# A change to a kernel

A Trainium2 kernel in raw Bass. Each change is traced through the code before it is run; then its result is given, and at the end why.

## The inputs

The reference program's inputs, by name, type and shape:

~~~text
L0_attn_target: float32 [1, 2048, 128]
L0_attn_w_qkv: float32 [128, 384]
L0_attn_w_proj: float32 [128, 128]
L0_attn_b_proj: float32 [128]
L0_attn_ln_gamma: float32 [128]
L0_attn_ln_beta: float32 [128]
L0_ffn_cn_w1: float32 [128, 128]
L0_ffn_cn_b1: float32 [128]
L0_ffn_cn_w2: float32 [128, 64]
L0_ffn_cn_b2: float32 [64]
L0_ffn_cn_w3: float32 [64, 32]
L0_ffn_cn_b3: float32 [32]
L0_ffn_cn_w4: float32 [32, 1]
L0_ffn_cn_b4: float32 [1]
L0_ffn_gc_w1: float32 [128, 64]
L0_ffn_gc_b1: float32 [64]
L0_ffn_gc_w2: float32 [64, 32]
L0_ffn_gc_b2: float32 [32]
L0_ffn_gc_w3: float32 [32, 1]
L0_ffn_gc_b3: float32 [1]
L0_ffn_adaptive_range: float32 [1]
L1_attn_w_qkv: float32 [128, 384]
L1_attn_b_qkv: float32 [384]
L1_attn_a_q: float32 [8, 16]
L1_attn_b_q: float32 [16, 8]
L1_attn_a_v: float32 [8, 16]
L1_attn_b_v: float32 [16, 8]
L1_attn_w_proj: float32 [128, 128]
L1_attn_b_proj: float32 [128]
L1_ffn_router: float32 [128, 8]
L1_ffn_experts_gate: float32 [8, 128, 64]
L1_ffn_experts_up: float32 [8, 128, 64]
L1_ffn_experts_down: float32 [8, 64, 128]
L1_ffn_shared_gate: float32 [128, 128]
L1_ffn_shared_up: float32 [128, 128]
L1_ffn_shared_down: float32 [128, 128]
~~~

## The kernel

This version passes the check below. Parts that the changes do not touch are left out, as marked.

~~~python
import itertools
import math
import numpy as np
import concourse.bass as bass
from concourse import mybir
from contextlib import ExitStack
fp32 = mybir.dt.float32
bf16 = mybir.dt.bfloat16
ALU = mybir.AluOpType
ACT = mybir.ActivationFunctionType
AX = mybir.AxisListType
P = 128
N = 2048
CW = 512
NC = N // CW
TW = 128
NT = N // TW
TPC = CW // TW
# ... lines 19 to 22 left out
HEADS = 16
HD = P // HEADS
# ... lines 25 to 29 left out
HALF = 64
# ... lines 31 to 34 left out
SUB = HALF // HEADS
VC, VW = 32, 16
HALF_CW = CW // 2
TWO_ONES = float(np.array([0x3F803F80], np.uint32).view(np.float32)[0])
EXPERTS = 8
ED = 64
GROUPS = EXPERTS // 2 + 1
def chunk(t, c):
    return t[:, c * CW:(c + 1) * CW]
def tile(t, i):
    return t[:, i * TW:(i + 1) * TW]
class Names:
    def __init__(self, nc, stack, prefix):
        self.nc, self.stack, self.prefix = nc, stack, prefix
    def sem(self, name):
        return self.stack.enter_context(self.nc.semaphore(f"{self.prefix}_{name}"))
    def sb(self, name, shape, dt):
        return self.stack.enter_context(self.nc.sbuf_tensor(f"{self.prefix}_{name}", shape, dt))
    def dram(self, name, shape, dt):
        return self.nc.dram_tensor(f"{self.prefix}_{name}", shape, dt, kind="Internal").ap()
class Constants:
    EARLY = ("cn_w1", "cn_w2", "cn_w3", "cn_w4", "gc_w1", "gc_w2", "gc_w3", "cn_b1", "cn_b2", "cn_b3", "cn_b4",
             "gc_b1", "gc_b2", "gc_b3", "arange")
    LORA = ("aqT", "bq", "avT", "bv", "wqT1", "wvT1", "bq1", "bv1", "wproj1", "bproj1")
    LATE = ("wqkv0", "wproj0", "bproj0", "gamma", "beta", "wqkv1", "bk1", "router", "s_gate", "s_up", "s_down")
    def __init__(self, nc, n, dram, k):
        self.nc, self.dram, self.k = nc, dram, k
        for name in self.EARLY + self.LORA + self.LATE:
            k[name] = n.sb(name, list(dram[name].shape), fp32)
# ... lines 64 to 70 stand in the diff
        k["sign"] = n.sb("sign", [P, 1], fp32)
        k["ident"] = n.sb("ident", [P, P], fp32)
# ... lines 73 to 87 left out
        k["wl"] = {name: n.sb("wl" + name, [P, P], fp32) for name in "qv"}
        k["bias_q"], k["bias_v"], k["bias_o"] = (n.sb(name, [P, 1], fp32) for name in ("bias_q", "bias_v", "bias_o"))
# ... lines 90 to 96 stand in the diff
            sp.dma_start(chunk(k["x"], c), chunk(dram["x"], c)).then_inc(self.x_in[c], 16)
        for name in self.EARLY:
            sp.dma_start(k[name][:, :], dram[name]).then_inc(self.early_in, 16)
        for name in self.LORA:
# ... lines 101 to 107 left out
    def sp_halves(self, sp):
        k = self.k
        sp.wait_ge(self.made, self.IDENT_MADE)
# ... lines 111 to 113 left out
                    sp.dma_start(k[half][HALF * j:HALF * j + HALF, h, :], k[whole][HALF * h:HALF * h + HALF, -TW:])\
                        .then_inc(self.late_in, 16)
# ... lines 116 to 122 stand in the diff
        nc.vector.memset(k["max_ones"][:, :], 0.0)
        nc.vector.memset(k["var_of"][:, :, :], 0.0).then_inc(self.filled, 1)
# ... lines 125 to 130 left out
        dve.wait_ge(self.filled, 4)
        nc.vector.memset(k["v_op"][:, :, :, HD:HD + 1], 1.0).then_inc(self.filled, 1)
# ... lines 133 to 138 stand in the diff
        pool.memset(k["id32"][:, :], 0.0)
        pool.memset(k["mask_q"][:, :], 0.0)
# ... lines 141 to 146 stand in the diff
                           base=0, pattern=[[-1, P]], channel_multiplier=1)
        pool.affine_select(out=k["identb"][:, :], in_=k["identb"][:, :], compare_op=ALU.not_equal, fill=1.0,
                           base=0, pattern=[[-1, P]], channel_multiplier=1)
        pool.affine_select(out=k["mask_q"][:, TW:], in_=k["mask_q"][:, TW:], compare_op=ALU.is_ge, fill=MASK,
                           base=0, pattern=[[-1, TW]], channel_multiplier=1)
        pool.affine_select(out=k["id32"][:, :], in_=k["id32"][:, :], compare_op=ALU.not_equal, fill=1.0,
                           base=0, pattern=[[-1, 32]], channel_multiplier=1).then_inc(made, 1)
        for b in range(1, 4):
            pool.wait_ge(made, 2 + b)
            pool.affine_select(out=k["id32"][:, :], in_=k["id32"][:, :], compare_op=ALU.not_equal, fill=1.0,
                               base=-32 * b, pattern=[[-1, 32]], channel_multiplier=1).then_inc(made, 1)
        pool.memset(k["q_all"][:, :, :].bitcast(fp32), 0.0).then_inc(cleared, 1)
        pool.memset(k["k_all"][:, :, :].bitcast(fp32), 0.0).then_inc(cleared, 1)
        pool.wait_ge(made, 6)
        rows = k["id32"][:, :].rearrange("p (a j d) -> p a j d", a=2, j=2)
        for w, firsts in enumerate((Q_ROWS, K_ROWS)):
            for p, starts in firsts.items():
                for r in starts:
                    out = k["select"][:, w, p, :, :].rearrange("p a (j r) -> p a j r", j=2)[:, :, :, r:r + HD]
                    pool.tensor_copy(out, rows).then_inc(made, 1)
        pool.wait_ge(made, self.SELECT_MADE)
# ... lines 168 to 174 left out
        pool.affine_select(out=k["spread"][:, :, :, :], in_=k["spread"][:, :, :, :], compare_op=ALU.is_equal,
                           fill=0.0, base=0, pattern=[[-1, SUB], [-SUB, HEADS], [0, HD]], channel_multiplier=1)
        pool.affine_select(out=k["pick"][:, :, :, :], in_=k["pick"][:, :, :, :], compare_op=ALU.is_equal,
                           fill=0.0, base=0, pattern=[[-2, EXPERTS // 2], [-1, 2], [0, ED]],
                           channel_multiplier=1).then_inc(cleared, 1)
        for part in (1, 2):
            pool.wait_ge(cleared, 5 + part)
            pool.affine_select(out=k["pick"][:, :, :, :], in_=k["pick"][:, :, :, :], compare_op=ALU.not_equal,
                               fill=1.0, base=-EXPERTS * part, pattern=[[-2, EXPERTS // 2], [-1, 2], [0, ED]],
                               channel_multiplier=1).then_inc(cleared, 1)
    SELECT_MADE, ROWS_CLEARED, ALL_CLEARED = 18, 4, 8
class Norm:
# ... lines 187 to 200 stand in the diff
        mm.then_inc(self.var_ready, 1)
    def pe_spread(self, pe, i, c, bank):
        pe.wait_ge(self.inverted, NC * i + c + 1)
        for u in range(TPC):
# ... lines 205 to 213 stand in the diff
        cen = chunk(self.k["cen"], c)
        self.nc.vector.tensor_tensor(chunk(self.k["sq"], c), cen, cen, ALU.mult).then_inc(self.squared, 1)
# ... lines 216 to 218 left out
    def dve_norm(self, dve, i, c, dst, bank):
        dve.wait_ge(self.spread, NC * i + c + 1)
        self.nc.vector.tensor_tensor(chunk(dst, c), chunk(self.k["cen"], c), self.ps[:, bank, :], ALU.mult)\
            .then_inc(self.out, 1)
    def dve_affine(self, dve, i, c, add_to, bank, done):
        dve.wait_ge(self.spread, NC * i + c + 1)
        cen = chunk(self.k["cen"], c)
        self.nc.vector.scalar_tensor_tensor(out=cen, in0=cen, scalar=self.k["gamma"][:, 0:1], in1=self.ps[:, bank, :],
                                            op0=ALU.mult, op1=ALU.mult).then_inc(self.out, 1)
# ... lines 228 to 236 stand in the diff
            .then_inc(self.std_ready, 1)
class Coupled:
    SUMS, GLOBAL, LORA = 7, 7, 6
    def __init__(self, nc, n, ps, k, norm, ln, x_done, earlier):
        first = earlier is None
        self.nc, self.ps, self.k, self.norm, self.ln, self.x_done, self.first = nc, ps, k, norm, ln, x_done, first
        self.xn, self.x = k["xn"], k["x"]
        self.h1, self.h2, self.h3 = k["h1"], k["h2"], k["h3"]
        self.th, self.base, self.step, self.turned = k["th"], k["base"], k["step"], k["turned"]
# ... lines 246 to 249 left out
        if earlier is None:
            self.summed, self.halves = n.sem("summed"), n.sem("halves")
            self.g_mm, self.g_act, self.scal = n.sem("g_mm"), n.sem("g_act"), n.sem("scal")
            self.w1_done, self.h1_ready, self.w2_done = n.sem("w1_done"), n.sem("h1_ready"), n.sem("w2_done")
            self.h2_ready, self.w3_done, self.h3_ready = n.sem("h2_ready"), n.sem("w3_done"), n.sem("h3_ready")
            self.w4_done, self.th_ready = n.sem("w4_done"), n.sem("th_ready")
            self.turned_in = [n.sem(f"turned_in{c}") for c in range(NC)]
            self.base_ready, self.step_ready, self.updated = n.sem("base_ready"), n.sem("step_ready"), n.sem("updated")
# ... lines 258 to 264 left out
        self.use = 0 if earlier is None else 1
        self.start, self.end = CYCLES * self.use, CYCLES * self.use + CYCLES
        if first:
            self.bd_mm, self.bd_ready = n.sem("bd_mm"), n.sem("bd_ready")
            self.w_mm, self.bias_ready = n.sem("w_mm"), n.sem("bias_ready")
# ... lines 270 to 275 left out
    def pe(self, pe, begun):
        ps, k, xn = self.ps, self.k, self.xn
# ... lines 278 to 296 left out
        if self.first:
            pe.wait_ge(k["constants"].early_in, Constants.EARLY_IN)
        for s in range(self.start, self.end):
# ... lines 300 to 305 left out
            if s > self.start:
                w1(s, 2)
                w2(s, 0)
                w1(s, 3)
                w3(s, 0)
                w2(s, 1)
                w4(s, 0)
                w3(s, 1)
                w4(s, 1)
                if self.first and s == self.start + 1:
                    pe.wait_ge(self.bd_ready, 2)
                    for b, (name, _, _, w_t) in enumerate(lora_parts):
                        pe.matmul(ps[:, self.LORA, 2 * P + P * b:2 * P + P * b + P], k[w_t][:, :], k["bd"][name][:, :],
                                  start=True, stop=True, skip_group_check=True)
                        pe.matmul(ps[:, self.LORA, b:b + 1], k["bd"][name][:, :], k["b" + name + "1"][:, :],
                                  start=True, stop=True, skip_group_check=True).then_inc(self.w_mm, 1)
# ... lines 322 to 325 left out
            for c in range(NC):
                mm = pe.matmul(ps[0:H2, self.GLOBAL, 0:1], k["gc_w1"][:, :], self.total[:, c:c + 1],
                               start=(c == 0), stop=(c == NC - 1))
            mm.then_inc(self.g_mm, 1)
            w3(s, 0)
            pe.wait_ge(self.g_act, 3 * self.use + 1)
            pe.matmul(ps[0:H3, self.GLOBAL, 1:2], k["gc_w2"][:, :], self.g1[:, :], start=True, stop=True,
                      skip_group_check=True).then_inc(self.g_mm, 1)
            w1(s, 3)
            pe.wait_ge(self.g_act, 3 * self.use + 2)
            pe.matmul(ps[:, self.GLOBAL, 2:3], k["gc_w3"][:, :], self.g2[:, :], start=True, stop=True,
                      skip_group_check=True).then_inc(self.g_mm, 1)
# ... lines 338 to 341 left out
            if self.first:
                pe.wait_ge(k["constants"].lora_in, Constants.LORA_IN)
                pe.wait_ge(k["constants"].made, Constants.IDENT_MADE)
                for b, (name, a_t, b_m, _) in enumerate(lora_parts):
                    for u in range(2):
                        mm = pe.matmul(ps[:, self.LORA, P * b:P * b + P], k[a_t][:, u, :], k[b_m][:, u, :],
                                       start=(u == 0), stop=(u == 1))
                    mm.then_inc(self.bd_mm, 1)
        if self.first:
            pe.wait_ge(self.bias_ready, 2)
            pe.matmul(ps[:, self.LORA, 2:3], k["wproj1"][:, :], k["bias_v"][:, :], start=True, stop=True,
                      skip_group_check=True).then_inc(self.w_mm, 1)
    def sp(self, sp):
        for s in range(self.start, self.end):
            for c in range(NC):
                if s > self.start:
# ... lines 358 to 363 left out
    def act(self, act):
        nc, ps, k = self.nc, self.ps, self.k
# ... lines 366 to 383 left out
        if self.first:
            act.wait_ge(k["constants"].early_in, Constants.EARLY_IN)
# ... lines 386 to 430 left out
    def dve_update(self, dve, s, c):
# ... lines 432 to 437 left out
        nc.vector.tensor_tensor(chunk(self.xn, c), chunk(self.base, c), chunk(self.step, c), ALU.add).then_inc(self.updated, 1)
# ... lines 439 to 443 left out
        nc, ps, k = self.nc, self.ps, self.k
# ... lines 445 to 451 left out
        nc, ps, k = self.nc, self.ps, self.k
# ... lines 453 to 457 left out
    def dve_bias(self, dve):
        dve.wait_ge(self.w_mm, 3)
        self.nc.vector.tensor_tensor(self.k["bias_o"][:, :], self.ps[:, self.LORA, 2:3], self.k["bproj1"][:, :], ALU.add)\
            .then_inc(self.bias_ready, 1)
    def dve(self, dve):
        nc, ps, k = self.nc, self.ps, self.k
# ... lines 464 to 494 left out
class Experts:
    def __init__(self, nc, n, ps, k, norm, ln, next_ln):
        self.nc, self.ps, self.k, self.norm, self.ln, self.next_ln = nc, ps, k, norm, ln, next_ln
        self.xn, self.x = k["xn"], k["x"]
        self.routed, self.lg_ready, self.chain, self.exped = n.sem("routed"), n.sem("lg_ready"), n.sem("chain"), n.sem("exped")
        self.parted, self.turned, self.coef_ready = n.sem("parted"), n.sem("turned"), n.sem("coef_ready")
        self.gate_done, self.up_done, self.silued = n.sem("gate_done"), n.sem("up_done"), n.sem("silued")
        self.gated, self.bc_done, self.hid_ready = n.sem("gated"), n.sem("bc_done"), n.sem("hid_ready")
        self.down_done, self.added = n.sem("down_done"), n.sem("added")
        self.steps = [(c, GROUPS - 1) for c in range(NC)] + [(c, g) for c in range(NC) for g in range(GROUPS - 1)]
        self.links = 0
    BC, TURN, DOWN = 4, 5, 6
# ... lines 507 to 509 left out
    def pe(self, pe, spread_late, before=None):
        ps, k, xn, steps = self.ps, self.k, self.xn, self.steps
        turn = ps[:, self.TURN, :].bitcast(bf16)
        def router(r):
            pe.wait_ge(self.norm.out, NC * self.ln + 2 * r + 2)
            for t in range(2 * TPC * r, 2 * TPC * r + 2 * TPC):
                mm = pe.matmul(ps[:, self.TURN - r, EXPERTS * t:EXPERTS * t + EXPERTS], tile(xn, t), k["router"][:, :],
                               start=True, stop=True, skip_group_check=True)
            mm.then_inc(self.routed, 1)
# ... lines 519 to 540 left out
        def transposes(r):
# ... lines 542 to 545 left out
            for t in range(2 * TPC):
                mm = pe.transpose(turn[0:3 * EXPERTS, TW * t:TW * t + TW],
                                  k["parts"][:, 2 * TPC * r + t, :, :].rearrange("p a e -> p (a e)"), k["identb"][:, :])
            mm.then_inc(self.turned, 1)
# ... lines 550 to 556 left out
        pe.wait_ge(k["constants"].late_in, Constants.LATE_IN)
        pe.wait_ge(k["constants"].cleared, Constants.ALL_CLEARED)
# ... lines 559 to 562 left out
        if before is not None:
            before.pe_shares(pe, NC - 1, self.BC)
        gate_up(0)
        if before is not None:
            before.pe_project(pe, NC - 1, self.BC)
        gate_up(1)
        if before is None:
# ... lines 570 to 576 stand in the diff
                down(i - 1)
            if i == 1 and before is not None:
                norm.pe_spread(pe, self.ln, NC - 1, self.BC)
            if i + 2 < len(steps):
                gate_up(i + 2)
            if i == 0 and before is not None:
                norm.pe_var(pe, self.ln, NC - 1, self.BC)
# ... lines 584 to 591 left out
            if ln is not None:
# ... lines 593 to 610 stand in the diff
        turn = ps[:, self.TURN, :].bitcast(bf16)
# ... lines 612 to 616 left out
        for i in range(len(self.steps)):
# ... lines 618 to 624 stand in the diff
                r = 0 if i == 4 else 1
# ... lines 626 to 630 left out
                act.wait_ge(self.hid_ready, i - 1)
# ... lines 632 to 642 stand in the diff
        lg, pr, pa, sc, rank, coef, parts = (k[name] for name in ("lg", "pr", "pa", "sc", "rank", "coef", "parts"))
# ... lines 644 to 648 left out
        def logits(r):
            tiles = slice(2 * TPC * r, 2 * TPC * r + 2 * TPC)
            scores = ps[:, self.TURN - r, 2 * TPC * EXPERTS * r:2 * TPC * EXPERTS * (r + 1)].rearrange("p (t e) -> p t e", e=EXPERTS)
            dve.wait_ge(self.routed, r + 1)
            link(nc.vector.tensor_reduce(top[:, tiles, 0], scores, AX.X, ALU.max))
            nc.vector.tensor_tensor(lg[:, tiles, :], scores, top[:, tiles, :].to_broadcast([P, 2 * TPC, EXPERTS]),
                                    ALU.subtract).then_inc(self.lg_ready, 1)
# ... lines 656 to 712 left out
        if before is not None:
            before.dve_divide(dve, last, self.BC)
        probabilities(0)
        shared(0)
        if before is not None:
# ... lines 718 to 724 stand in the diff
            self.norm.dve_invert(dve, self.ln, last)
# ... lines 726 to 728 left out
        if before is not None:
            self.norm.dve_norm(dve, self.ln, last, self.xn, self.BC)
# ... lines 731 to 737 left out
        norm, ln = self.norm, self.next_ln
        for i in range(NC, len(steps)):
# ... lines 740 to 751 left out
            if g == 0 and c >= 1:
# ... lines 753 to 767 stand in the diff
    def __init__(self, causal):
# ... lines 769 to 798 left out
    def with_ends(self, order):
        last = max(i for i, o in enumerate(order) if o[0] == "fill")
# ... lines 801 to 880 left out
class Attention:
    ST, SUM, MX = 3, 3, 4
    def __init__(self, nc, n, ps, k, causal, lora, weights, wproj, bproj, into, out_done, done, norm, ln, end_bank, earlier):
        self.nc, self.ps, self.k, self.causal, self.lora = nc, ps, k, causal, lora
        self.plan = Plan(causal)
        self.NP = 12 if causal else 8
        self.weights, self.wproj, self.bproj, self.into, self.out_done = weights, wproj, bproj, into, out_done
        self.done, self.norm, self.ln, self.end_bank = done, norm, ln, end_bank
        self.xn, self.num = k["xn"], k["cen"]
# ... lines 890 to 934 left out
        for bank, w in ((k_bank, 1), (q_bank, 0)):
# ... lines 936 to 953 left out
        for i, bank, w in ((2 * c, k_bank, 1), (2 * c + 1, q_bank, 0)):
# ... lines 955 to 966 left out
    def act_values(self, act, c):
        act.wait_ge(self.v_done, c + 1)
        if self.causal and c == 0:
            act.wait_ge(self.k["constants"].filled, Constants.FILLED)
# ... lines 971 to 973 left out
    def dve_rest(self, dve, c):
        k_bank, q_bank = self.qk_banks(c)
        for i, bank, w in ((2 * c, k_bank, 1), (2 * c + 1, q_bank, 0)):
            dve.wait_ge(self.hi_ready, i + 1)
            hi, rest = chunk(self.k["part"][:, w, 0, :], c), chunk(self.rest[w], c)
            if self.lora:
                self.nc.vector.scalar_tensor_tensor(out=rest, in0=self.ps[:, bank, :], scalar=self.bias[w][:, 0:1], in1=hi,
                                                    op0=ALU.add, op1=ALU.subtract).then_inc(self.rest_ready, 1)
            else:
                self.nc.vector.tensor_tensor(rest, self.ps[:, bank, :], hi, ALU.subtract).then_inc(self.rest_ready, 1)
    def pool_low(self, pool, c):
        for i, w in ((2 * c, 1), (2 * c + 1, 0)):
            pool.wait_ge(self.mid_ready, i + 1)
            pool.tensor_tensor(chunk(self.k["part"][:, w, 2, :], c), chunk(self.rest[w], c),
                               chunk(self.k["part"][:, w, 1, :], c), ALU.subtract).then_inc(self.lo_ready, 1)
    def build_bank(self, b):
        return (0, 4, 1, 5, 0, 4)[b] if self.causal else self.BUILD_BANKS[b]
    def pe_build(self, pe, b):
        w, pair, c = self.built[b]
        rows = slice(32 * (pair // 2), 32 * (pair // 2) + 32)
        if self.causal and b == 0:
            pe.wait_ge(self.k["constants"].made, Constants.SELECT_MADE)
# ... lines 996 to 1017 left out
        for p in range(3):
            mm = pe.matmul(self.ps[:, self.build_bank(b), :], self.k["select"][rows, w, p, pair % 2, :],
                           chunk(self.k["part"][rows, w, p, :], c), start=(p == 0), stop=(p == 2))
        mm.then_inc(self.built_mm, 1)
    def act_build(self, act, b):
        w, pair, c = self.built[b]
        act.wait_ge(self.built_mm, b + 1)
        if self.causal and b == 1:
            act.wait_ge(self.k["constants"].cleared, Constants.ROWS_CLEARED)
# ... lines 1027 to 1032 left out
    def dve_build(self, dve, b):
        w, pair, c = self.built[b]
        dve.wait_ge(self.built_mm, b + 1)
        if self.causal and b == 0:
            dve.wait_ge(self.k["constants"].cleared, Constants.ROWS_CLEARED)
        self.nc.vector.tensor_scalar(chunk(self.k["k_all"][:, pair, :], c), self.ps[:, self.build_bank(b), :],
                                     self.k["max_ones"][:, 0:1], None, ALU.add).then_inc(self.k_built, 1)
    def pe_end(self, pe, c, piece):
        bank, half = self.end_bank + c, piece % 2
        cols = slice(HALF_CW * half, HALF_CW * half + HALF_CW)
        own = slice(CW * c + HALF_CW * half, CW * c + HALF_CW * half + HALF_CW)
        if piece < 2:
# ... lines 1045 to 1047 left out
            if self.causal and piece == 0 and c == 0:
                pe.wait_ge(self.k["constants"].cleared, Constants.ALL_CLEARED)
            w = CW // SUB
            for t in range(SUB // 2 * half, SUB // 2 * half + SUB // 2):
                mm = pe.matmul(self.ps[:, bank, w * t:w * t + w], self.k["spread"][:, t, :, :].rearrange("p h d -> p (h d)"),
                               self.k["den"][:, c, :], start=True, stop=True, skip_group_check=True)
            if half:
                mm.then_inc(self.spread, 1)
        elif piece < 4:
            pe.wait_ge(self.normed, c + 1)
            mm = pe.matmul(self.ps[:, bank, cols], self.wproj, self.num[:, own], start=True, stop=True, skip_group_check=True)
            if half:
# ... lines 1060 to 1069 stand in the diff
            self.dve_divide(dve, c, bank)
# ... lines 1071 to 1077 stand in the diff
        q_all, k_all, v_op, maxparts, prob, q_max = (k[name] for name in ("q_all", "k_all", "v_op", "maxparts", "prob", "q_max"))
        diagonal = self.diagonal
# ... lines 1080 to 1090 left out
        def fill(m, f):
# ... lines 1092 to 1105 left out
            for j in range(2):
                head = slice(HALF * j, HALF * j + HALF)
                mm = pe.matmul(ps[:, MX + 2 * (u % 2) + j, 0:width], q_all[head, pair, q0:q0 + TW],
                               k_all[head, pair, CW * kc:CW * kc + width], start=True, stop=True)
            if causal and kc == c and qt >= 2:
                for h in range(2):
                    for j in range(2):
                        head = slice(HALF * j, HALF * j + HALF)
                        mm = pe.matmul(ps[:, MX + 2 * (u % 2) + j, width - TW:width], k["ident_h"][head, h, :],
                                       k["hide_q"][head, h, :], start=False, stop=True, skip_group_check=True)
            mm.then_inc(self.mx_filled, 1)
        def turn_max(m):
# ... lines 1118 to 1127 left out
            for qt in range(TPC):
                mm = pe.matmul(tile(out, qt), maxparts[:, qt, :], k["identb"][:, :], start=False, stop=True,
                               skip_group_check=True)
            mm.then_inc(self.st_filled, 1)
# ... lines 1132 to 1145 left out
        def sum_values(t):
# ... lines 1147 to 1154 left out
            first = q0 // TW
            for half in range(2):
                for j in range(2):
                    g = 2 * half + j
                    weights = v_op[:, i, 2 * pair + j, :]
                    if causal:
                        own = prob[:, (2 * t + j) % NP, :].rearrange("p (b h e) -> p b h e", b=TPC, h=2)[:, first:TPC, half, :]
# ... lines 1162 to 1167 left out
            mm.then_inc(self.pv_done, 1)
        if causal:
            pe.wait_ge(k["constants"].late_in, Constants.LATE_IN)
# ... lines 1171 to 1216 left out
        nc, ps, k, plan, ST, SUM, NP = self.nc, self.ps, self.k, self.plan, self.ST, self.SUM, self.NP
# ... lines 1218 to 1253 left out
        nc, ps, k, plan, MX = self.nc, self.ps, self.k, self.plan, self.MX
# ... lines 1255 to 1389 left out
def macaron(nc, dram, out):
    with ExitStack() as stack:
        n = Names(nc, stack, "m")
        ps = stack.enter_context(nc.psum_tensor("ps", [P, 8, CW], fp32))
        k = {"x": n.sb("x", [P, N], fp32), "xn": n.sb("xn", [P, N], fp32)}
        x, xn = k["x"], k["xn"]
        k["cen"], k["sq"], k["warm"] = n.sb("cen", [P, N], fp32), n.sb("sq", [P, N], fp32), n.sb("warm", [P, 3], fp32)
        constants = k["constants"] = Constants(nc, n, dram, k)
# ... lines 1398 to 1420 left out
        x_done, att_done, stored = n.sem("x_done"), n.sem("att_done"), n.sem("stored")
        k["std"] = n.sb("std", [32, NC, TW], fp32)
        norm, norm_m = Norm(nc, Names(nc, stack, "n"), ps, k), Norm(nc, Names(nc, stack, "nm"), ps, k)
        LN_M = 0
        LN_A, LN_B, LN_C, LN_D, LN_E, LN_F = range(6)
        ffn_a = Coupled(nc, Names(nc, stack, "af"), ps, k, norm, LN_A, x_done, None)
# ... lines 1427 to 1437 left out
        with nc.Block() as block:
# ... lines 1439 to 1460 left out
            def _(pe):
                def keep_clock(count):
                    for _ in range(count):
# ... lines 1464 to 1472 stand in the diff
                for c in (0, 1):
                    norm.pe_spread(pe, LN_A, c, c)
# ... lines 1475 to 1484 stand in the diff
                norm.pe_spread(pe, LN_B, 1, 1)
                norm.pe_var(pe, LN_B, 3, 3)
                pe.wait_ge(constants.late_in, Constants.LATE_IN)
                pe.wait_ge(norm.out, NC * LN_B + 1)
                att_b.pe_queries_keys(pe, 0)
                norm.pe_spread(pe, LN_B, 2, 2)
                pe.wait_ge(norm.out, NC * LN_B + 2)
                att_b.pe_queries_keys(pe, 1)
                norm.pe_spread(pe, LN_B, 3, 3)
                pe.wait_ge(norm.out, NC * LN_B + 3)
# ... lines 1495 to 1497 left out
                pe.wait_ge(norm.out, NC * LN_B + 4)
# ... lines 1499 to 1502 left out
                def b_end(phase, c):
                    if phase == 0:
                        att_b.pe_shares(pe, c, c)
                    elif phase == 1:
# ... lines 1507 to 1520 stand in the diff
                        norm.pe_spread(pe, LN_C, c, c)
                for t in range(8 + NC - 1):
                    for c in range(NC):
                        if 0 <= t - c < 8:
                            b_end(t - c, c)
# ... lines 1526 to 1535 stand in the diff
                norm.pe_spread(pe, LN_D, 1, NC + 1)
                norm.pe_var(pe, LN_D, 3, NC + 3)
# ... lines 1538 to 1544 stand in the diff
                norm.pe_var(pe, LN_E, 3, 7)
                norm.pe_spread(pe, LN_E, 2, 6)
                pe.wait_ge(norm.out, NC * LN_E + 2)
                att_e.pe_queries_keys(pe, 1)
                norm.pe_spread(pe, LN_E, 3, 7)
# ... lines 1550 to 1552 left out
                for c in (0, 1, 2):
                    norm.pe_var(pe, LN_F, c, 5 + c)
# ... lines 1555 to 1557 left out
            @block.vector
# ... lines 1559 to 1565 stand in the diff
                norm.dve_norm(dve, LN_A, 1, xn, 1)
                ffn_a.dve_total(dve, 0)
                norm.dve_norm(dve, LN_A, 2, xn, 2)
                ffn_a.dve_total(dve, 1)
                norm.dve_norm(dve, LN_A, 3, xn, 3)
                ffn_a.dve_total(dve, 2)
                ffn_a.dve_total(dve, 3)
# ... lines 1573 to 1584 stand in the diff
                    norm.dve_norm(dve, ln, 1, xn, bank + 1)
                    norm.dve_invert(dve, ln, 3)
                ffn_end(ffn_a, LN_B, 0)
                ffn_a.dve_bias(dve)
                att_b.dve_rest(dve, 0)
                norm.dve_norm(dve, LN_B, 2, xn, 2)
                norm.dve_norm(dve, LN_B, 3, xn, 3)
                att_b.dve_rest(dve, 1)
# ... lines 1593 to 1598 left out
                def b_end(phase, c):
# ... lines 1600 to 1602 left out
                        att_b.dve_divide(dve, c, c)
# ... lines 1604 to 1616 stand in the diff
                        norm.dve_norm(dve, LN_C, c, xn, c)
# ... lines 1618 to 1623 left out
                norm.dve_norm(dve, LN_C, 2, xn, 2)
                norm.dve_norm(dve, LN_C, 3, xn, 3)
# ... lines 1626 to 1628 left out
                ffn_end(ffn_c, LN_D, NC)
                norm.dve_norm(dve, LN_D, 2, xn, NC + 2)
                norm.dve_norm(dve, LN_D, 3, xn, NC + 3)
# ... lines 1632 to 1638 stand in the diff
                norm.dve_norm(dve, LN_E, 2, xn, 6)
                att_e.dve_rest(dve, 1)
                norm.dve_norm(dve, LN_E, 3, xn, 7)
# ... lines 1642 to 1651 left out
            def _(act):
                def warm(function):
                    col = (ACT.Sqrt, ACT.Gelu, ACT.Exp).index(function)
                    nc.scalar.activation(k["warm"][:, col:col + 1], k["eps"][:, :], function)
# ... lines 1656 to 1662 stand in the diff
                ffn_a.act(act)
# ... lines 1664 to 1672 stand in the diff
                ffn_end(LN_B, 0, ACT.Exp)
                for c in (0, 1):
                    att_b.act_high(act, c)
# ... lines 1676 to 1683 left out
                att_b.act_loop(act)
# ... lines 1685 to 1695 stand in the diff
                    for c in range(NC):
                        if 0 <= t - c < 8:
                            b_end(t - c, c)
                warm(ACT.Gelu)
                ffn_c.act(act)
                ffn_end(LN_D, NC, ACT.Exp)
# ... lines 1702 to 1710 stand in the diff
                att_e.act_values(act, 0)
# ... lines 1712 to 1717 left out
                for c in (0, 1, 2):
                    norm.act_root(act, LN_F, c, 5 + c)
# ... lines 1720 to 1753 left out
def kernel(**inputs):
# ... lines 1755 to 1758 left out
    dram = {name: nc.dram_tensor(f"in_{name}", a.shape, mybir.dt.from_np(a.dtype), kind="ExternalInput").ap()
# ... lines 1760 to 1764 left out
~~~

## The check

Each version is built for the chip and then run in the instruction-level simulator with its race detector on. The run must end, and the outputs must be finite and agree with the reference within bounds. A version can fail by a data race, a semaphore race, a deadlock, NaN or inf, wrong values, a read of memory that it has not written, or a refusal by the build. The simulator fills memory that was never written with NaN and refuses most reads of bytes that still belong to an earlier tile.

## Change 1, to the kernel above

~~~diff
--- before.py
+++ after.py
@@ -64,7 +64,7 @@
         k["e_gate"] = n.sb("e_gate", [P, EXPERTS, ED], fp32)
         k["e_up"] = n.sb("e_up", [P, EXPERTS, ED], fp32)
         k["e_down"] = n.sb("e_down", [P, EXPERTS // 2, P], fp32)
-        k["mean_of"] = n.sb("mean_of", [P, P], fp32)
+        k["centre_of"] = n.sb("centre_of", [P, P], fp32)
         k["var_of"] = n.sb("var_of", [P, TPC, 32], fp32)
         k["row_of"] = n.sb("row_of", [32, TPC, TW], fp32)
         k["eps"] = n.sb("eps", [P, 1], fp32)
@@ -90,7 +90,7 @@
         self.x_in = [n.sem(f"x_in{c}") for c in range(NC)]
         self.early_in, self.lora_in, self.late_in = n.sem("early_in"), n.sem("lora_in"), n.sem("late_in")
         self.filled, self.made, self.cleared = n.sem("filled"), n.sem("made"), n.sem("cleared")
-    ROWS_MADE, IDENT_MADE, CLEARED = 2, 3, 6
+    CENTRE_MADE, ROWS_MADE, IDENT_MADE, CLEARED = 2, 2, 3, 6
     def sp(self, sp):
         k, dram = self.k, self.dram
         for c in range(NC):
@@ -116,7 +116,6 @@
     EARLY_IN, LORA_IN, LATE_IN = 16 * len(EARLY), 16 * len(LORA), 16 * (len(LATE) + 3 + 8)
     def dve(self, dve):
         nc, k = self.nc, self.k
-        nc.vector.memset(k["mean_of"][:, :], 1.0 / P)
         nc.vector.memset(k["eps"][:, :], EPS)
         for b, sign in enumerate((1.0, -1.0, -1.0, 1.0)):
             nc.vector.memset(k["sign"][32 * b:32 * b + 32, :], sign)
@@ -133,6 +132,7 @@
     FILLED = 5
     def pool(self, pool):
         k, made, cleared = self.k, self.made, self.cleared
+        pool.memset(k["centre_of"][:, :], -1.0 / P)
         pool.memset(k["row_of"][:, :, :], 0.0)
         pool.memset(k["ident"][:, :], 0.0)
         pool.memset(k["identb"][:, :], 0.0)
@@ -141,6 +141,8 @@
         pool.memset(k["maxparts"][:, :, :], 0.0)
         pool.memset(k["select"][:, :, :, :, :], 0.0).then_inc(made, 1)
         pool.wait_ge(made, 1)
+        pool.affine_select(out=k["centre_of"][:, :], in_=k["centre_of"][:, :], compare_op=ALU.not_equal, fill=1.0 - 1.0 / P,
+                           base=0, pattern=[[-1, P]], channel_multiplier=1)
         pool.affine_select(out=k["row_of"][:, :, :], in_=k["row_of"][:, :, :], compare_op=ALU.not_equal, fill=1.0,
                            base=0, pattern=[[-1, TPC], [0, TW]], channel_multiplier=1).then_inc(made, 1)
         pool.affine_select(out=k["ident"][:, :], in_=k["ident"][:, :], compare_op=ALU.not_equal, fill=1.0,
@@ -187,14 +189,15 @@
     def __init__(self, nc, n, ps, k):
         self.nc, self.ps, self.k = nc, ps, k
         self.std = k["std"]
-        self.mean_ready, self.centred, self.squared = n.sem("mean_ready"), n.sem("centred"), n.sem("squared")
+        self.centre_ready, self.centred, self.squared = n.sem("centre_ready"), n.sem("centred"), n.sem("squared")
         self.var_ready, self.std_ready, self.inverted = n.sem("var_ready"), n.sem("std_ready"), n.sem("inverted")
         self.spread, self.out = n.sem("spread"), n.sem("out")
-    def pe_mean(self, pe, i, c, src, bank):
-        pe.matmul(self.ps[:, bank, :], self.k["mean_of"][:, :], chunk(src, c), start=True, stop=True)\
-            .then_inc(self.mean_ready, 1)
+    def pe_centre(self, pe, i, c, src, bank):
+        pe.matmul(self.ps[:, bank, :], self.k["centre_of"][:, :], chunk(src, c), start=True, stop=True)\
+            .then_inc(self.centre_ready, 1)
     def pe_var(self, pe, i, c, bank):
         pe.wait_ge(self.squared, NC * i + c + 1)
+        pe.wait_ge(self.centred, NC * i + c + 1)
         for u in range(TPC):
             mm = pe.matmul(self.ps[0:32, bank, 0:TW], self.k["var_of"][:, u, :], tile(self.k["sq"], TPC * c + u),
                            start=(u == 0), stop=(u == TPC - 1))
@@ -205,9 +208,9 @@
             mm = pe.matmul(tile(self.ps[:, bank, :], u), self.k["row_of"][:, u, :], self.std[:, c, :],
                            start=True, stop=True, skip_group_check=True)
         mm.then_inc(self.spread, 1)
-    def dve_centre(self, dve, i, c, src, bank):
-        dve.wait_ge(self.mean_ready, NC * i + c + 1)
-        self.nc.vector.tensor_tensor(chunk(self.k["cen"], c), chunk(src, c), self.ps[:, bank, :], ALU.subtract)\
+    def dve_centre(self, dve, i, c, bank):
+        dve.wait_ge(self.centre_ready, NC * i + c + 1)
+        self.nc.vector.tensor_copy(chunk(self.k["cen"], c), self.ps[:, bank, :])\
             .then_inc(self.centred, 1)
     def dve_square(self, dve, i, c):
         dve.wait_ge(self.centred, NC * i + c + 1)
@@ -228,9 +231,9 @@
         dve.wait_ge(self.out, NC * i + c + 1)
         self.nc.vector.scalar_tensor_tensor(out=chunk(add_to, c), in0=cen, scalar=self.k["beta"][:, 0:1],
                                             in1=chunk(add_to, c), op0=ALU.add, op1=ALU.add).then_inc(done, 1)
-    def act_square(self, act, i, c):
-        act.wait_ge(self.centred, NC * i + c + 1)
-        self.nc.scalar.activation(chunk(self.k["sq"], c), chunk(self.k["cen"], c), ACT.Square).then_inc(self.squared, 1)
+    def act_square(self, act, i, c, bank):
+        act.wait_ge(self.centre_ready, NC * i + c + 1)
+        self.nc.scalar.activation(chunk(self.k["sq"], c), self.ps[:, bank, :], ACT.Square).then_inc(self.squared, 1)
     def act_root(self, act, i, c, bank):
         act.wait_ge(self.var_ready, NC * i + c + 1)
         self.nc.scalar.activation(self.std[:, c, :], self.ps[0:32, bank, 0:TW], ACT.Sqrt, bias=self.k["eps"][0:32, 0:1])\
@@ -570,7 +573,7 @@
             router(1)
         else:
             pe.wait_ge(before.out_done, before.done + NC)
-            self.norm.pe_mean(pe, self.ln, NC - 1, self.x, self.BC)
+            self.norm.pe_centre(pe, self.ln, NC - 1, self.x, self.BC)
         norm, ln, x = self.norm, self.next_ln, self.x
         for i in range(len(steps)):
             if i >= 1:
@@ -593,18 +596,18 @@
                 if i == 10:
                     pe.wait_ge(self.added, NC + 1)
                     pe.wait_ge(self.coef_ready, 2)
-                    norm.pe_mean(pe, ln, 0, x, self.TURN)
+                    norm.pe_centre(pe, ln, 0, x, self.TURN)
                 elif i == 12:
                     norm.pe_var(pe, ln, 0, self.TURN)
                 elif i == 14:
                     norm.pe_spread(pe, ln, 0, self.TURN)
                 elif i == 16:
                     pe.wait_ge(norm.out, NC * ln + 1)
-                    norm.pe_mean(pe, ln, 1, x, self.TURN)
+                    norm.pe_centre(pe, ln, 1, x, self.TURN)
                 elif i == 18:
                     norm.pe_var(pe, ln, 1, self.TURN)
                     pe.wait_ge(self.added, NC + 3)
-                    norm.pe_mean(pe, ln, 2, x, self.DOWN)
+                    norm.pe_centre(pe, ln, 2, x, self.DOWN)
         down(len(steps) - 1)
     def act(self, act, before=None):
         nc, ps, k = self.nc, self.ps, self.k
@@ -618,7 +621,7 @@
             if i == 5:
                 exponentials(1)
             if i == 2 and before is not None:
-                self.norm.act_square(act, self.ln, NC - 1)
+                self.norm.act_square(act, self.ln, NC - 1, self.BC)
             if i == 3 and before is not None:
                 self.norm.act_root(act, self.ln, NC - 1, self.BC)
             if i == 4 or i == 11:
@@ -632,11 +635,11 @@
             nc.scalar.activation(k["act_g"][:, i % 2, :], ps[:, i % 2, :], ACT.Silu).then_inc(self.silued, 1)
             if self.next_ln is not None:
                 if i == 13:
-                    self.norm.act_square(act, self.next_ln, 0)
+                    self.norm.act_square(act, self.next_ln, 0, self.TURN)
                 elif i == 14:
                     self.norm.act_root(act, self.next_ln, 0, self.TURN)
                 elif i == 19:
-                    self.norm.act_square(act, self.next_ln, 1)
+                    self.norm.act_square(act, self.next_ln, 1, self.TURN)
     def dve(self, dve, before=None):
         nc, ps, k, steps = self.nc, self.ps, self.k, self.steps
         last = NC - 1
@@ -718,7 +721,7 @@
             before.dve_add(dve, last, self.BC)
         best(0, 0)
         if before is not None:
-            self.norm.dve_centre(dve, self.ln, last, self.x, self.BC)
+            self.norm.dve_centre(dve, self.ln, last, self.BC)
         shared(1)
         best(0, 1)
         if before is not None:
@@ -753,15 +756,15 @@
                 add(NC + c - 1, i)
             if ln is not None:
                 if i == 11:
-                    norm.dve_centre(dve, ln, 0, self.x, self.TURN)
+                    norm.dve_centre(dve, ln, 0, self.TURN)
                 elif i == 14:
                     norm.dve_invert(dve, ln, 0)
                 elif i == 16:
                     norm.dve_norm(dve, ln, 0, self.xn, self.TURN)
                 elif i == 17:
-                    norm.dve_centre(dve, ln, 1, self.x, self.TURN)
+                    norm.dve_centre(dve, ln, 1, self.TURN)
                 elif i == 19:
-                    norm.dve_centre(dve, ln, 2, self.x, self.DOWN)
+                    norm.dve_centre(dve, ln, 2, self.DOWN)
         add(2 * NC - 1, len(steps))
 class Plan:
     AHEAD = 6
@@ -1060,10 +1063,10 @@
                 mm.then_inc(self.projected, 1)
         else:
             pe.wait_ge(self.out_done, self.done + c + 1)
-            mm = pe.matmul(self.ps[:, bank, cols], self.k["mean_of"][:, :], self.into[:, own], start=True, stop=True,
+            mm = pe.matmul(self.ps[:, bank, cols], self.k["centre_of"][:, :], self.into[:, own], start=True, stop=True,
                            skip_group_check=True)
             if half:
-                mm.then_inc(self.norm.mean_ready, 1)
+                mm.then_inc(self.norm.centre_ready, 1)
     def dve_end(self, dve, c, piece):
         bank = self.end_bank + c
         if piece == 1:
@@ -1071,7 +1074,7 @@
         elif piece == 3:
             self.dve_add(dve, c, bank)
         elif piece == 5:
-            self.norm.dve_centre(dve, self.ln, c, self.into, bank)
+            self.norm.dve_centre(dve, self.ln, c, bank)
             self.norm.dve_square(dve, self.ln, c)
     def pe_loop(self, pe):
         ps, k, plan, causal, ST, SUM, MX, NP = self.ps, self.k, self.plan, self.causal, self.ST, self.SUM, self.MX, self.NP
@@ -1464,9 +1467,10 @@
                         pe.matmul(ps[:, 2, :], k["identb"][:, :], k["maxparts"][:, :, :].rearrange("p q r -> p (q r)"),
                                   start=True, stop=True)
                 pe.wait_ge(constants.filled, 3)
+                pe.wait_ge(constants.made, Constants.CENTRE_MADE)
                 for c in range(NC):
                     pe.wait_ge(constants.x_in[c], 16)
-                    norm.pe_mean(pe, LN_A, c, x, c)
+                    norm.pe_centre(pe, LN_A, c, x, c)
                 for c in range(NC):
                     norm.pe_var(pe, LN_A, c, c)
                 pe.wait_ge(constants.made, Constants.ROWS_MADE)
@@ -1475,10 +1479,10 @@
                 ffn_a.pe(pe, False)
                 for c in (0, 1, 2):
                     pe.wait_ge(x_done, A_DONE + c + 1)
-                    norm.pe_mean(pe, LN_B, c, x, c)
+                    norm.pe_centre(pe, LN_B, c, x, c)
                 norm.pe_var(pe, LN_B, 0, 0)
                 pe.wait_ge(x_done, A_DONE + 4)
-                norm.pe_mean(pe, LN_B, 3, x, 3)
+                norm.pe_centre(pe, LN_B, 3, x, 3)
                 norm.pe_var(pe, LN_B, 1, 1)
                 norm.pe_spread(pe, LN_B, 0, 0)
                 norm.pe_var(pe, LN_B, 2, 2)
@@ -1507,14 +1511,14 @@
                         att_b.pe_project(pe, c, NC + c)
                     elif phase == 2:
                         pe.wait_ge(att_done, c + 1)
-                        norm_m.pe_mean(pe, LN_M, c, xn, c)
+                        norm_m.pe_centre(pe, LN_M, c, xn, c)
                     elif phase == 3:
                         norm_m.pe_var(pe, LN_M, c, c)
                     elif phase == 4:
                         norm_m.pe_spread(pe, LN_M, c, c)
                     elif phase == 5:
                         pe.wait_ge(x_done, B_DONE + c + 1)
-                        norm.pe_mean(pe, LN_C, c, x, c)
+                        norm.pe_centre(pe, LN_C, c, x, c)
                     elif phase == 6:
                         norm.pe_var(pe, LN_C, c, c)
                     elif c < 2:
@@ -1526,10 +1530,10 @@
                 ffn_c.pe(pe, False)
                 for c in (0, 1, 2):
                     pe.wait_ge(x_done, C_DONE + c + 1)
-                    norm.pe_mean(pe, LN_D, c, x, NC + c)
+                    norm.pe_centre(pe, LN_D, c, x, NC + c)
                 norm.pe_var(pe, LN_D, 0, NC)
                 pe.wait_ge(x_done, C_DONE + 4)
-                norm.pe_mean(pe, LN_D, 3, x, NC + 3)
+                norm.pe_centre(pe, LN_D, 3, x, NC + 3)
                 norm.pe_var(pe, LN_D, 1, NC + 1)
                 norm.pe_spread(pe, LN_D, 0, NC)
                 norm.pe_var(pe, LN_D, 2, NC + 2)
@@ -1538,7 +1542,7 @@
                 moe_d.pe(pe, True)
                 att_e.pe_queries_keys(pe, 0)
                 pe.wait_ge(moe_d.added, 2 * NC)
-                norm.pe_mean(pe, LN_E, 3, x, 7)
+                norm.pe_centre(pe, LN_E, 3, x, 7)
                 norm.pe_var(pe, LN_E, 2, 6)
                 norm.pe_spread(pe, LN_E, 1, Experts.TURN)
                 att_e.pe_values(pe, 0)
@@ -1559,7 +1563,7 @@
             def _(dve):
                 constants.dve(dve)
                 for c in range(NC):
-                    norm.dve_centre(dve, LN_A, c, x, c)
+                    norm.dve_centre(dve, LN_A, c, c)
                 for c in range(NC):
                     norm.dve_invert(dve, LN_A, c)
                 norm.dve_norm(dve, LN_A, 0, xn, 0)
@@ -1573,12 +1577,12 @@
                 ffn_a.dve(dve)
                 def ffn_end(ffn, ln, bank):
                     ffn.dve_update(dve, ffn.end - 1, 2)
-                    norm.dve_centre(dve, ln, 0, x, bank)
+                    norm.dve_centre(dve, ln, 0, bank)
                     ffn.dve_update(dve, ffn.end - 1, 3)
-                    norm.dve_centre(dve, ln, 1, x, bank + 1)
-                    norm.dve_centre(dve, ln, 2, x, bank + 2)
+                    norm.dve_centre(dve, ln, 1, bank + 1)
+                    norm.dve_centre(dve, ln, 2, bank + 2)
                     norm.dve_invert(dve, ln, 0)
-                    norm.dve_centre(dve, ln, 3, x, bank + 3)
+                    norm.dve_centre(dve, ln, 3, bank + 3)
                     norm.dve_invert(dve, ln, 1)
                     norm.dve_norm(dve, ln, 0, xn, bank)
                     norm.dve_invert(dve, ln, 2)
@@ -1604,13 +1608,13 @@
                     elif phase == 1:
                         att_b.dve_add(dve, c, NC + c)
                     elif phase == 2:
-                        norm_m.dve_centre(dve, LN_M, c, xn, c)
+                        norm_m.dve_centre(dve, LN_M, c, c)
                     elif phase == 3:
                         norm_m.dve_invert(dve, LN_M, c)
                     elif phase == 4:
                         norm_m.dve_affine(dve, LN_M, c, x, c, x_done)
                     elif phase == 5:
-                        norm.dve_centre(dve, LN_C, c, x, c)
+                        norm.dve_centre(dve, LN_C, c, c)
                     elif phase == 6:
                         norm.dve_invert(dve, LN_C, c)
                     elif c < 2:
@@ -1632,7 +1636,7 @@
                 moe_d.dve(dve)
                 norm.dve_invert(dve, LN_E, 1)
                 att_e.dve_rest(dve, 0)
-                norm.dve_centre(dve, LN_E, 3, x, 7)
+                norm.dve_centre(dve, LN_E, 3, 7)
                 norm.dve_norm(dve, LN_E, 1, xn, Experts.TURN)
                 norm.dve_invert(dve, LN_E, 2)
                 norm.dve_invert(dve, LN_E, 3)
@@ -1656,7 +1660,7 @@
                 act.wait_ge(constants.filled, 3)
                 warm(ACT.Sqrt)
                 for c in range(NC):
-                    norm.act_square(act, LN_A, c)
+                    norm.act_square(act, LN_A, c, c)
                 for c in range(NC):
                     norm.act_root(act, LN_A, c, c)
                 warm(ACT.Gelu)
@@ -1664,9 +1668,9 @@
                 def ffn_end(ln, bank, then):
                     warm(ACT.Sqrt)
                     for c in range(3):
-                        norm.act_square(act, ln, c)
+                        norm.act_square(act, ln, c, bank + c)
                     norm.act_root(act, ln, 0, bank)
-                    norm.act_square(act, ln, 3)
+                    norm.act_square(act, ln, 3, bank + 3)
                     for c in range(1, NC):
                         norm.act_root(act, ln, c, bank + c)
                     warm(then)
@@ -1685,11 +1689,11 @@
                 warm(ACT.Sqrt)
                 def b_end(phase, c):
                     if phase == 2:
-                        norm_m.act_square(act, LN_M, c)
+                        norm_m.act_square(act, LN_M, c, c)
                     elif phase == 3:
                         norm_m.act_root(act, LN_M, c, c)
                     elif phase == 5:
-                        norm.act_square(act, LN_C, c)
+                        norm.act_square(act, LN_C, c, c)
                     elif phase == 6:
                         norm.act_root(act, LN_C, c, c)
                 for t in range(8 + NC - 1):
@@ -1702,9 +1706,9 @@
                 moe_d.act(act)
                 warm(ACT.Sqrt)
                 norm.act_root(act, LN_E, 1, Experts.TURN)
-                norm.act_square(act, LN_E, 2)
+                norm.act_square(act, LN_E, 2, 6)
                 att_e.act_high(act, 0)
-                norm.act_square(act, LN_E, 3)
+                norm.act_square(act, LN_E, 3, 7)
                 att_e.act_middle(act, 0)
                 norm.act_root(act, LN_E, 2, 6)
                 norm.act_root(act, LN_E, 3, 7)
~~~

### Trace

1. Hunks in order.
- Buffers: `mean_of` becomes `centre_of`, [P, P] fp32, same size.
- Constants: `CENTRE_MADE = 2` is added. The DVE memset of `mean_of` goes. Pool gains a memset of `centre_of` to -1/P and an `affine_select` that puts 1-1/P on the diagonal.
- `Norm`: `mean_ready` becomes `centre_ready`. `pe_mean` becomes `pe_centre`. `pe_var` gains a wait on `centred`. `dve_centre` becomes a `tensor_copy` from PSUM. `act_square` takes a bank, waits on `centre_ready` and reads PSUM.
- `Experts.pe/act/dve`: calls with banks BC=4, TURN=5, DOWN=6.
- `Attention.pe_end/dve_end`: new weight and semaphore names.
- Block bodies: LN_A banks 0..3, LN_B 0..3, LN_M and LN_C bank c, LN_D NC+c, LN_E 5, 5, 6, 7. PE gains one wait on `made`.

2. Is the matrix right? `base=0, pattern=[[-1, P]], channel_multiplier=1` gives p-j. `not_equal` keeps -1/P off the diagonal and fills 1-1/P where p = j. The matrix is symmetric, so use as the stationary operand gives x - mean(x) in every output row. 1/128 and 127/128 are exact in fp32. The output is the centred value up to rounding, and no wrong value follows from the algebra.

3. Is `centre_of` complete before its first read? Pool memsets it before the `select` memset, whose completion makes `made` 1, and Pool waits for 1. The select on `centre_of` then precedes the one on `row_of`, which raises `made` to 2. Each Q7 core takes its queue in strict FIFO and an instruction completes only when all eight cores are done. The `row_of` completion therefore comes after every core's `centre_of` share. PE reads after `pe.wait_ge(constants.made, Constants.CENTRE_MADE)`, which covers it.

4. Do the counts on `made` and `filled` move? The new select has no increment, so `row_of` remains 2 and the ident group 3. The removed DVE memset also had no increment, so `filled` 3 still arrives. The waits `2 + b` in the `id32` loop for b=1..3 remain 3, 4, 5. These counts hold.

5. Are the new operands legal? The copy and the Square ACTIVATE each have one PSUM source, fp32, and an SBUF destination. [P, 512] fp32 fills one bank. Both are permitted.

6. Does anyone still need the old read of `x`? `dve_centre` no longer reads it. PE reads x chunk c under `x_in[c]` for LN_A and under `x_done` or, for LN_E, `added` later. A later DVE write to x on that path follows a DVE wait on `centre_ready`, raised by the matmul that read x. Nothing is left open there.

7. Is `sq` overwritten too early, now that ACT does not wait for `centred`? Among the `Norm` methods, the last reader of `sq` chunk c is the preceding layer's `pe_var`, earlier on PE than the new `pe_centre`. Matmuls complete in program order, so `centre_ready` at NC*i+c+1 implies that read is over. Uses of `sq` in left-out lines cannot be judged.

8. Does `pe_var` write the bank while a reader is active? It writes `ps[0:32, bank, 0:TW]`. ACT's read ends at `squared` and DVE's at `centred`, and both are waited for. For LN_A c=0 both thresholds are 1, for c=2 both 3, for c=3 both 4. The added wait is what closes DVE's read against this write.

9. Can that added wait deadlock? For LN_A, DVE issues the four centres directly after the constants and needs only `centre_ready` 1..4, all raised before the first `pe_var`. In `Experts`, for next_ln chunk 1, PE issues `pe_centre` at i=16, DVE centres at i=17 and ACT squares at i=19. The old chain already needed `centred` before `squared`, so no new cyclic edge appears.

10. Is bank 6 preserved for LN_E chunk 2? PE fills it at i=18 after `added` reaches NC+3. DVE copies at i=19, and ACT squares it only after `moe_d.act`. Between them stand `down(18)`, `down(19)` and `att_e.pe_queries_keys(pe, 0)`. The down and `qk_banks` bodies are left out, so their banks cannot be settled here.

11. Which order holds between ACT and DVE on a centred bank? Take LN_A c=0. PE raises `centre_ready` to 1. DVE is held by `dve.wait_ge(self.centre_ready, NC * i + c + 1)`, threshold 1, then reads `self.ps[:, bank, :]` of bank 0. ACT is held by `act.wait_ge(self.centre_ready, NC * i + c + 1)`, also 1, then reads the same 128 partitions and 512 columns of bank 0. Previously ACT waited on `centred` and read SBUF. No semaphore now runs from one reader to the other.

12. Could another wait separate them? ACT has `filled` 3 and `warm(ACT.Sqrt)` before its loop. DVE's constants continue past `filled` 4, and its loop follows. Neither waits for the other's read. By c=3 both are released at 4 on bank 3. Each read takes hundreds of nanoseconds, so slight skew still leaves overlap.

13. Is a pair of reads harmless? As plain bytes, yes. The Trainium skill's PSUM page says otherwise for banks: ScalarE-read with VectorE-read on one bank and quadrant raises `PSUM_COLLISION` and colliding readers mostly get wrong data. Step 11's pair is exactly that, in all four quadrants. The wait added in `pe_var` orders only PE behind them.

14. Does it recur? Middle trip: LN_C, c=1, bank 1, both thresholds NC*LN_C+2. `ffn_end` for LN_B and LN_D has the same pair in banks 0..3 and 4..7. In `Experts` with `before`, DVE and ACT share BC. The `Attention.dve_end` path squares on DVE itself from `cen`, so it has no second engine reading.

15. Weighing: constants, counts, arithmetic and `pe_var` ordering hold on the printed lines. The finding is the unordered same-bank reading by ACT and DVE, met first at LN_A bank 0, before any output. The remaining doubt is whether the detector counts a conflict of two reads. The expected outcome is a PSUM bank conflict reported between `dve_centre` and `act_square`.

Verdict before the run: it fails with a data race (chance of passing: 36 in 100).

### Result

The version failed with a data race.

~~~text
PsumBankConflict: PSUM bank conflict (core 0): Activation READ(ps) and the earlier DVE READ(ps) both use PSUM bank 0, partitions 0-31, and nothing orders them: the earlier instruction is DVE instruction #16 and engine Activation is only synchronized with DVE instructions through #13.
Prior Instruction I-13952 : DVE TensorCopy wait:S[n_centre_ready]>=1 out=[dt.float32@m_cen_set:[[2048, 128], [1, 512]]] in=[dt.float32@ps_set:[[4096, 128], [1, 512]]]  update:S[n_centred]++1
Current Instruction I-16850 : ACT Activation wait:S[n_centre_ready]>=1 out=[dt.float32@m_sq_set:[[2048, 128], [1, 512]]] in=[dt.float32@ps_set:[[4096, 128], [1, 512]], 0, 1, 0] func=ActivationFunctionType.Square  update:S[n_squared]++1
~~~

## Trying a fix

Step 11 found this pair: DVE #16 is the LN_A chunk 0 copy, Activation is synchronized through DVE #13 only, and both wait for `n_centre_ready` 1 and read bank 0. The shared `act_square` must also wait for `centred`, which orders every caller's bank.

~~~diff
--- before.py
+++ after.py
@@ -234,4 +234,5 @@
     def act_square(self, act, i, c, bank):
         act.wait_ge(self.centre_ready, NC * i + c + 1)
+        act.wait_ge(self.centred, NC * i + c + 1)
         self.nc.scalar.activation(chunk(self.k["sq"], c), self.ps[:, bank, :], ACT.Square).then_inc(self.squared, 1)
     def act_root(self, act, i, c, bank):
~~~

The copy raises `centred` on completion, so Square starts only after DVE has left the bank, in every layer. Square still reads PSUM. The earlier code had the same wait at the same calls, so no new deadlock or count error is expected. The remaining risk is bank 6 in LN_E: ACT reads it late, and the left-out bodies may let PE reuse it first. That looks unlikely. Chance of passing: 88 in 100.

The patched version passed the check.

The run confirms the cause and the cure: ACT's PSUM read now follows DVE's in every call of `act_square`, though the patched version was not run on a chip. The Square keeps its PSUM source; the overlap of the two reads is given up, which is not allowed on the same quadrants of one bank anyway. The `centred` wait in `pe_var` is now implied by `squared`. The forecast's "looks unlikely" for bank 6 was a guess at left-out bodies; the check found no fault there.

## Why change 1 failed

Two engines must not access one PSUM bank and quadrant at once, two reads included. The rule comes from the Trainium skill's PSUM page, and the check enforces it. On a chip the result is at risk whenever the two reads overlap. Before the change the bank held the mean, and only DVE read it there: `act_square` waited on `centred` and read `cen` in SBUF. After the change both engines wait on `centre_ready` alone and read the same bank.

The trace in hindsight. The forecast before the run of the change was right, and steps 11 to 13 decided it. The result settles step 15's doubt: the detector does count two reads. Step 10 left bank 6 open and step 7 left unseen uses of `sq` open. The failing run stopped at the first conflict and settled neither; the patched version passed with both in place, so the check found no fault in them there. The recurrences in step 14 follow from the code. The one added wait covers them through the shared `act_square`, but no run tested them separately.

To carry over. When a change lets two engines access the same PSUM bank and quadrant, whether they read or write, check that one engine waits for the other's access to complete. Moving a ScalarE operand from an SBUF copy to the bank that VectorE reads is one such change. A wait on the shared matmul's semaphore orders neither reader against the other.
